# A change to a kernel

A Trainium2 kernel in raw Bass. Each change is traced through the code before it is run; then its result is given, and at the end why.

## The inputs

From the reference program:

~~~python
kernel_name = 'mk_decoder_postln_d1_seqx_r8_cc8c5e'
~~~

The reference program's inputs, by name, type and shape:

~~~text
x: float32 [32, 64, 256]
ctx_2048: float32 [32, 64, 256]
L0_attn_w_project: float32 [768, 256]
L0_attn_w_out: float32 [256, 256]
L0_xattn_Wq: float32 [64, 64]
L0_xattn_bq: float32 [64]
L0_xattn_Wk: float32 [64, 64]
L0_xattn_bk: float32 [64]
L0_xattn_Wv: float32 [64, 64]
L0_xattn_bv: float32 [64]
L0_xattn_Wo: float32 [64, 64]
L0_xattn_bo: float32 [64]
L0_ffn_w1: float32 [1024, 256]
L0_ffn_b1: float32 [1024]
L0_ffn_ln_g: float32 [1024]
L0_ffn_ln_b: float32 [1024]
L0_ffn_w2: float32 [256, 1024]
L0_ffn_b2: float32 [256]
~~~

## The kernel

This version passes the check below. Parts that the changes do not touch are left out, as marked.

~~~python
from contextlib import ExitStack
import numpy as np
import concourse.bass as bass
from concourse import mybir
ALU = mybir.AluOpType
ACT = mybir.ActivationFunctionType
AXL = mybir.AxisListType
F32 = mybir.dt.float32
BF16 = mybir.dt.bfloat16
P = 128
D = 256
NPAIR = 16
SEQ = 64
SH, SD = 16, 16
XH, XC = 8, 8
INNER = 1024
# ... lines 17 to 20 left out
HALF, HH = 64, XH // 2
ROW_M = 6 * XC
K_MAX, K_EXP = ROW_M, ROW_M + 2
XW = ("qA", "qB", "kA", "kB", "v", "o")
# ... lines 25 to 31 stand in the diff
        self.v = 2 * turn + off
        self.p = off % 2
        self.uses = turn + off // 2
        self.ring, self.rounds = off % 3, off // 3
        self.slot, self.laps = off % 4, off // 4
    def plus(self, n):
        return Pair(self.turn, self.off + n)
class Event:
    def __init__(self, sem, steps):
        self.sem, self.steps = sem, steps
    def at(self, pair, step):
        return self.steps * pair.v + step
def build_layer(nc, x, xT, ctx, wpT, woT, xW, xB, rows, w1T, w2T, attn_tables, rotary_tables, out):
    with ExitStack() as outer:
# ... lines 46 to 48 left out
        def bank(name, dt=F32):
            return es.enter_context(nc.psum_tensor(name, [P, 2048 // (2 if dt == BF16 else 4)], dt))
# ... lines 51 to 56 left out
        att_tab = sb("att_tab", [P, P + SEQ + 4])
# ... lines 58 to 70 left out
        row_tab = sb("row_tab", [P, SEQ + D + 3 * INNER])
# ... lines 72 to 75 left out
        wsum, wmean, winv = sb("wsum", [P, 2]), sb("wmean", [P, 2]), sb("winv", [P, 2])
# ... lines 77 to 81 left out
        US = sb("US", [P, 2, D])
        RD = sb("RD", [P, 16])
        AN = sb("AN", [P, 2, 2, SEQ])
# ... lines 85 to 87 left out
        g_b = [bank(f"g_b{n}") for n in range(2)]
        ln1 = event("ln1", 7)
        u_sb, ut_ps, u_nrm = event("u_sb", 2), event("ut_ps", 2), event("u_nrm", 4)
        at_ps, at_sb, xo_ps = event("at_ps"), event("at_sb"), event("xo_ps")
        ln2 = event("ln2", 7)
# ... lines 93 to 95 left out
        X = sb("X", [P, 2, D])
        XT = sb("XT", [P, 2, 2, P])
        C = sb("C", [P, 4, D])
        QK = sb("QK", [P, 4, P])
        KM = sb("KM", [P, 2, 4, P])
        VS = sb("VS", [P, D])
        VM = sb("VM", [P, 2, D])
        smax = sb("smax", [P, SH])
        SP = sb("SP", [P, SH, SEQ])
        ssum, srec = sb("ssum", [P, SH]), sb("srec", [P, SH])
        PT = sb("PT", [P, 8, P])
        AO = sb("AO", [P, 2, P])
        Y1, st1, mv1, rs1 = sb("Y1", [P, D]), sb("st1", [P, 6]), sb("mv1", [P, 2]), sb("rs1", [P, 3])
# ... lines 109 to 112 left out
        KA = sb("KA", [P, 6, HH, D], BF16)
        VA = sb("VA", [P, 2, 2, 2, XH, 32])
        MX = sb("MX", [P, 2, 2, HH, 2])
        MR = sb("MR", [64, P], BF16)
# ... lines 117 to 128 stand in the diff
        qk_ps, qk_sb, km = event("qk_ps"), event("qk_sb"), event("km", 2)
        vs_ps, vs_sb = event("vs_ps"), event("vs_sb", 3)
        crossed = sem("crossed")
        sc_ps, sc_sub = event("sc_ps"), event("sc_sub", 4)
        s_exp, s_sum, s_norm = event("s_exp", 2), event("s_sum", 2), event("s_norm")
        pt_ps, pt_sb = event("pt_ps", 2), event("pt_sb", 2)
        ao_ps, ao_sb, op_ps = event("ao_ps"), event("ao_sb"), event("op_ps")
# ... lines 136 to 146 left out
        s_wabs, s_wtot, s_wq = sem("s_wabs"), sem("s_wtot"), sem("s_wq")
# ... lines 148 to 151 left out
        def wait(eng, ev, pair, step):
            eng.wait_ge(ev.sem, ev.at(pair, step))
        def carry_wait():
            nc.vector.tensor_copy(unused[:], half[:])
        def real(pair):
            return 0 <= pair.v < NPAIR
        def has(pair, back):
            return not isinstance(pair.v, int) or pair.v >= back
        def tile_at(i, n):
            return i.plus(n // 16), n % 16
        def u_transpose(pe, i, b, ps):
            wait(pe, u_sb, i, b + 1)
            for u in range(2):
                for s4 in range(2):
                    q = 2 * u + s4
                    last = nc.tensor.transpose(ps[:, P * q:P * q + P], US[:, s4, P * u:P * u + P], ident)
            last.then_inc(ut_ps.sem, 1)
        def att_transpose(pe, i, ps):
            wait(pe, u_nrm, i, 4)
            for u in range(2):
                last = nc.tensor.transpose(ps[:, P * u:P * u + P], AN[:, u].rearrange("p b c -> p (b c)"), ident)
            last.then_inc(at_ps.sem, 1)
        def x_out_proj(pe, i, ps):
            wait(pe, at_sb, i, 1)
            nc.tensor.matmul(ps[:, 0:D], xw["o"], AT[:, :], start=True, stop=True).then_inc(xo_ps.sem, 1)
        def at_copy(act, i, g):
            wait(act, at_ps, i, 1)
            if has(i, 1):
                wait(act, xo_ps, i.plus(-1), 1)
            nc.scalar.activation(AT[:, :], g_b[g][:, 0:D], ACT.Identity, bias=xb["v"]).then_inc(at_sb.sem, 1)
        def square_sum(act, i):
            wait(act, ln2, i, 7)
            if has(i, 1):
                act.wait_ge(s_sq, i.v)
            nc.scalar.activation(sqs[:].unsqueeze(1), XALL[:, bass.ds(i.v, 1), :], ACT.Square,
                                 accum_out=sumsq[:, bass.ds(i.v, 1)]).then_inc(s_sq, 1)
        def u_norm(dve, i, b, g):
# ... lines 189 to 201 left out
        def norm2_stats(dve, i, g):
# ... lines 203 to 219 left out
        def rstd(pool, ev, i, mv, rs):
            wait(pool, ev, i, 3)
            nc.gpsimd.tensor_tensor(rs[:, 0:1], mv[:, 1:2], epsc[:], ALU.add).then_inc(ev.sem, 1)
            wait(pool, ev, i, 4)
            nc.gpsimd.tensor_tensor(rs[:, 1:2], rs[:, 0:1], half[:], ALU.pow).then_inc(ev.sem, 1)
            wait(pool, ev, i, 5)
            nc.gpsimd.tensor_scalar(rs[:, 2:3], mv[:, 0:1], rs[:, 1:2], -1.0, ALU.mult, ALU.mult).then_inc(ev.sem, 1)
        def bodies(eng, body):
            for k in range(-LEAD, NPAIR):
                body(Pair(0, k))
        @block.sync
        def _(sp):
            def load_x(a):
                if has(a, 2):
                    wait(sp, ln1, a.plus(-2), 1)
                sp.dma_start(X[:, a.p, :], x[bass.ds(a.v, 1)].rearrange("o p d -> (o p) d")).then_inc(ld_x[a.p], 16)
            def load_xT(a):
                if has(a, 2):
                    wait(sp, qk_ps, a.plus(-2), 1)
                    wait(sp, vs_ps, a.plus(-2), 1)
                sp.dma_start(XT[:, a.p], xT[bass.ds(a.v, 1)].rearrange("o p k t -> (o p) k t")).then_inc(ld_xT[a.p], 16)
            def load_c(j):
                if has(j, 4):
                    wait(sp, xv_ps, j.plus(-4), 1)
                    wait(sp, ro_ps["k"], j.plus(-4), 1)
                sp.dma_start(C[:, j.slot, :], ctx[bass.ds(j.v, 1)].rearrange("o p d -> (o p) d")).then_inc(ld_c[j.slot], 16)
            def store_parts(n, j):
                if has(j, 2):
                    sp.wait_ge(expand[n][j.plus(-2).ring], NEXPAND * (j.plus(-2).rounds + 1))
                wait(sp, split[n], j, 5)
                dst = parts_hbm[n][j.p].rearrange("t r x -> r t x")
                for slots, parts in (((0, 2), (0, 2)), ((2, 4), (1, 3))) if n == "q" else (((0, 3), (0, 3)), ((3, 4), (1, 2))):
                    sp.dma_start(dst[:, slice(*slots)], part[n][:, slice(*parts)]).then_inc(stored[n][j.p], 16)
# ... lines 253 to 258 stand in the diff
                    src = parts_hbm[n][j.p].rearrange("t (e c w) x -> e c t (w x)", e=2, c=XC)[e]
                    first = src[:, 0:1].broadcast_to([XC, 3, 2 * HH * D]) if n == "q" else src[:, 0:3]
                    for g, group in enumerate((first, src[:, 1:4])):
                        low = HALF * e + 3 * XC * g
                        sp.dma_start(dst[low:low + 3 * XC, 2 * j.ring:2 * j.ring + 2].rearrange("p b h x -> p (b h x)"),
                                     group).then_inc(expand[n][j.ring], 16)
            def cross_values(a):
                if has(a, 1):
                    wait(sp, ao_ps, a.plus(-1), 1)
                wait(sp, vs_sb, a, 1)
                for b in range(2):
                    src, dst = slice(SEQ * b, SEQ * b + SEQ), slice(SEQ - SEQ * b, 2 * SEQ - SEQ * b)
                    sp.dma_start(VM[dst, b].rearrange("p (j e f) -> p j e f", e=2, f=SD)[:, :, 1 - b],
                                 VS[src, :].rearrange("p (j e f) -> p j e f", e=2, f=SD)[:, :, 1 - b]).then_inc(crossed, 16)
            def max_rows(i, b):
                wait(sp, mt_sb, i, 2 * b + 2)
                for m in range(2):
                    sp.dma_start(QA[ROW_M + m:ROW_M + m + HALF + 1:HALF, 2 * i.ring + b].rearrange("e h (u t) -> e (h u) t", u=2),
                                 MR[32 * m:32 * m + 16, :]).then_inc(mrow[i.ring][b], 16)
            p0, p1, p2, p3 = (Pair(0, a) for a in range(4))
            sp.dma_start(wp[:], wpT.rearrange("(k p) n -> p k n", p=P)).then_inc(ld_wp, 16)
            load_xT(p0)
            sp.dma_start(att_tab[:], attn_tables).then_inc(ld_att, 16)
            load_c(p0)
            sp.dma_start(xw_all[:], xW).then_inc(ld_cross, 16)
            sp.dma_start(xb_all[:], xB).then_inc(ld_cross, 16)
            sp.dma_start(rot_tab[:], rotary_tables).then_inc(ld_cross, 16)
            load_xT(p1)
            load_x(p0)
            sp.dma_start(wout[:], woT.rearrange("(k p) n -> p k n", p=P)).then_inc(ld_cross, 16)
            load_c(p1)
# ... lines 290 to 322 stand in the diff
            last_read = {}
            def use(bank, ev, pair, step):
                if bank.name in last_read:
                    pe.wait_ge(*last_read[bank.name])
# ... lines 327 to 333 stand in the diff
                                                XT[:, a.p, k, :], start=k == 0, stop=k == 1)
# ... lines 335 to 347 stand in the diff
                    wait(pe, km, a, c + 1)
                    for r in range(2):
                        for b in range(2):
                            last = nc.tensor.matmul(g_b[r][SEQ * b:SEQ * b + SEQ, D * c:D * c + D],
                                                    QK[HALF * r:HALF * r + HALF, c, SEQ * b:SEQ * b + SEQ],
                                                    KM[HALF * r:HALF * r + HALF, c, :, SEQ * b:SEQ * b + SEQ],
                                                    start=False, stop=True, skip_group_check=True)
                last.then_inc(sc_ps.sem, 1)
# ... lines 356 to 369 stand in the diff
                for j in range(8):
                    for b in range(2):
                        col = P * (j // 4) + SEQ * b
                        last = nc.tensor.matmul(ps[32 * (j % 4):32 * (j % 4) + 32, col:col + SEQ],
                                                VM[:, b, 32 * j:32 * j + 32], PT[:, j, SEQ * b:SEQ * b + SEQ],
# ... lines 375 to 381 stand in the diff
                last.then_inc(op_ps.sem, 1)
            def rotary_proj(n, bank, j):
                pe.wait_ge(ld_cross, NCROSS)
                if n == "q":
                    wait(pe, ln1, j, 7)
# ... lines 387 to 390 left out
                ps = use(bank, ro_sb[n], j, 2)
                nc.tensor.matmul(ps[:, 0:D], xw[n + "A"], src, start=True, stop=True)
                nc.tensor.matmul(ps[:, D:2 * D], xw[n + "B"], src, start=True, stop=True).then_inc(ro_ps[n].sem, 1)
            def xv_proj(v):
                pe.wait_ge(ld_c[v.slot], 16 * (v.laps + 1))
                ps = use(g_b[1], xv_sb, v, 1)
                for s in range(2):
                    last = nc.tensor.matmul(ps[:, P * s:P * s + P], C[:, v.slot, P * s:P * s + P], xw["v"],
                                            start=True, stop=True)
                last.then_inc(xv_ps.sem, 1)
            def max_ready(i, n):
                if n == 0:
                    pe.wait_ge(expand["q"][i.ring], NEXPAND * (i.rounds + 1))
                    pe.wait_ge(expand["k"][i.ring], NEXPAND * (i.rounds + 1))
# ... lines 405 to 418 left out
            def max_transpose(i, b, g):
                ps = use(g_b[g], mt_sb, i, 2 * b + 2)
                wait(pe, mx_red, i, 8 * b + 8)
                nc.tensor.matmul(ps[0:16, 0:P], MX[:, b].rearrange("p e h u -> p (e h u)"), ident,
                                 start=True, stop=True).then_inc(mt_ps.sem, 1)
            def exp_ready(i, n):
                b = n // 8
                if n % 8 == 0:
                    pe.wait_ge(mrow[i.ring][b], NMROW * (i.rounds + 1))
                if has(i, 1) or n >= 2:
                    pe.wait_ge(e_sb.sem, 16 * i.v + n - 1)
            def exp_head(i, n, k):
                b, s4, sc, low = n // 8, (n // 4) % 2, (n // 2) % 2, HALF * (n % 2)
                h = 2 * s4 + k
                m = nc.tensor.matmul(e_b[n % 2][:, D * k:D * k + D],
                                     KA[low:low + K_EXP, 2 * i.ring + b, h, P * sc:P * sc + P],
                                     QA[low:low + K_EXP, 2 * i.ring + b, h, :], start=True, stop=True)
                if k == 1:
                    m.then_inc(e_ps.sem, 1)
            def pv_quad(i, m):
# ... lines 439 to 449 stand in the diff
            def weight_total(g):
                use(g_b[g], Event(s_wq, 0), Pair(0, 0), 1)
                pe.wait_ge(s_wabs, 2)
                pe.wait_ge(s_late, 4)
                nc.tensor.matmul(g_b[g][:, 0:2], ones[:], wsum[:], start=True, stop=True).then_inc(s_wtot, 1)
            pe.wait_ge(ld_wp, 16)
            pe.wait_ge(s_tab, 2)
            pe.wait_ge(s_init, NINIT)
            def body(i):
                prev, nxt, j, a = i.plus(-1), i.plus(1), i.plus(2), i.plus(3)
                for s in range(16):
# ... lines 461 to 468 left out
                        max_head(ahead, n, 1)
                    if real(i):
# ... lines 471 to 510 stand in the diff
        def _(act):
            def qk_copy(a):
                wait(act, qk_ps, a, 1)
# ... lines 514 to 533 stand in the diff
                for g in range(2):
                    wait(act, pt_ps, a, g + 1)
# ... lines 536 to 547 stand in the diff
                if b == 1 or has(i, 1):
                    act.wait_ge(mrow[before.ring][1 - b], NMROW * (before.rounds + 1))
                nc.scalar.activation(MR[0:16, :], g_b[g][0:16, 0:P], ACT.Copy, scale=-1.0).then_inc(mt_sb.sem, 1)
# ... lines 551 to 556 left out
            def u_copy(i, b):
                wait(act, pv, i, 4 * b + 4)
                if b == 1:
# ... lines 560 to 566 stand in the diff
            def xv_copy(v):
                wait(act, xv_ps, v, 1)
                if has(v, 2):
                    wait(act, pv, v.plus(-2), 8)
                act.wait_ge(s_ones, 1)
                nc.scalar.activation(VA[:, v.p].rearrange("p s b h c -> p (s b) h c")[:, :, :, 0:XC],
                                     g_b[1][:, 0:D].rearrange("p (q h c) -> p q h c", q=4, h=XH),
                                     ACT.Copy).then_inc(xv_sb.sem, 1)
            def weight_sum(k):
                act.wait_ge(ld_ffn, 48)
                nc.scalar.activation((w1q, w2q)[k][:].rearrange("p k n -> p (k n)"), (w1f, w2f)[k][:], ACT.Abs,
                                     accum_out=wsum[:, k:k + 1]).then_inc(s_wabs, 1)
            def weight_round(k):
                act.wait_ge(s_wq, 2)
                act.wait_ge(s_late, 4)
# ... lines 582 to 626 stand in the diff
            wait(pool, qk_sb, a, 1)
            for c in range(2):
                if has(a, 1):
                    wait(pool, sc_ps, a.plus(-1), 1)
                nc.gpsimd.tensor_tensor(KM[:, c], QK[:, 2 + c, :].unsqueeze(1).broadcast_to([P, 4, P]),
                                        kmask.unsqueeze(2).broadcast_to([P, 4, P]), ALU.mult).then_inc(km.sem, 1)
        def self_norm(eng, ops, a):
            wait(eng, s_sum, a, 2)
            ops.tensor_tensor(SP[:], SP[:], srec[:].unsqueeze(2).broadcast_to([P, SH, SEQ]),
                              ALU.mult).then_inc(s_norm.sem, 1)
        def split_parts(eng, ops, n, j):
# ... lines 638 to 640 left out
            ops.tensor_tensor(full[n][:], a, b, ALU.add).then_inc(ev.sem, 1)
            if has(j, 1):
                eng.wait_ge(stored[n][1 - j.p], NSTORE * (j.plus(-1).uses + 1))
            s0, s1, s2 = PART_SLOT[n]
            ops.tensor_tensor(part[n][:, s0, :], a, b, ALU.add).then_inc(ev.sem, 1)
# ... lines 646 to 649 left out
            wait(eng, ev, j, 4)
            ops.tensor_tensor(part[n][:, s2, :], full[n][:], part[n][:, s1, :], ALU.subtract).then_inc(ev.sem, 1)
# ... lines 652 to 665 stand in the diff
                                        smax[:].rearrange("p (c r k) -> p c r k", c=2, r=2)[:, :, r].unsqueeze(3)
                                        .broadcast_to([P, 2, 4, SEQ]), ALU.subtract).then_inc(sc_sub.sem, 1)
            def self_sum(a):
                wait(dve, s_exp, a, 2)
                if has(a, 1):
                    wait(dve, s_norm, a.plus(-1), 1)
                nc.vector.tensor_reduce(ssum[:], SP[:], AXL.X, ALU.add).then_inc(s_sum.sem, 1)
                wait(dve, s_sum, a, 1)
                nc.vector.reciprocal(srec[:], ssum[:]).then_inc(s_sum.sem, 1)
            def norm1_stats(a):
                wait(dve, op_ps, a, 1)
# ... lines 677 to 683 stand in the diff
                nc.vector.bn_aggr(mv1[:], st1[:]).then_inc(ln1.sem, 1)
            def rotate(n, bank, j):
# ... lines 686 to 688 left out
                for m, tab in ((0, cos), (1, sin)):
                    nc.vector.scalar_tensor_tensor(out=rot[n][:, m, :], in0=bank[:, D * m:D * m + D],
                                                   scalar=xb[n + "AB"[m]], in1=tab[:],
                                                   op0=ALU.add, op1=ALU.mult).then_inc(ro_sb[n].sem, 1)
            def max_tile(i, n):
# ... lines 694 to 697 left out
                nc.vector.tensor_reduce(MX[:, b, e, 2 * q:2 * q + 2, u],
                                        mx_b[n % 2][:, :].rearrange("p (e s) -> p e s", e=2),
                                        AXL.X, ALU.max).then_inc(mx_red.sem, 1)
            def mt_low(i, b, g):
                wait(dve, mt_sb, i, 2 * b + 1)
                nc.vector.scalar_tensor_tensor(out=MR[32:48, :], in0=g_b[g][0:16, 0:P], scalar=-1.0, in1=MR[0:16, :],
                                               op0=ALU.mult, op1=ALU.subtract).then_inc(mt_sb.sem, 1)
            def weight_clip(k, step):
# ... lines 706 to 709 left out
                else:
                    dve.wait_ge(s_wclip[k], 1)
# ... lines 712 to 722 stand in the diff
            def body(i):
                prev, nxt, j, a = i.plus(-1), i.plus(1), i.plus(2), i.plus(3)
                for s in range(16):
# ... lines 726 to 761 stand in the diff
            for t, v in ((epsc, EPS), (half, -0.5)):
                nc.gpsimd.memset(t[:], v).then_inc(s_init, 1)
            nc.gpsimd.memset(VM[:], 0.0).then_inc(s_init, 1)
            nc.gpsimd.memset(VA[:], 1.0).then_inc(s_ones, 1)
            for t, v in ((ones, 1.0), (halves, -0.5), (rnd, ROUND), (nrnd, -ROUND)):
# ... lines 767 to 772 stand in the diff
                    rstd(pool, ln1, j, mv1, rs1)
                if real(a):
# ... lines 775 to 787 stand in the diff
        qf, qb, qt_ps, qt_sb = event("qf"), event("qb"), event("qt_ps"), event("qt_sb")
        f_ps, f_sb, silu = event("f_ps"), event("f_sb"), event("silu")
        def at(i, n):
            return isinstance(i.v, int) and i.v == n
        def bodies1(eng, body):
            for t in range(5):
                body(Pair(0, t), [t - k >= 0 for k in range(4)])
            with eng.Fori(0, 5) as turn:
                body(Pair(turn, 5), [True] * 4)
                body(Pair(turn, 6), [True] * 4)
            for t in range(15, 19):
                body(Pair(0, t), [t - k < NPAIR for k in range(4)])
# ... lines 800 to 804 left out
        YB = sb("YB", [P, 2, INNER])
        t_b = [bank(f"t_b{n}", BF16) for n in range(2)]
        f_b = [es.enter_context(nc.psum_tensor(f"f_b{n}", [P, INNER], F32)) for n in range(2)]
# ... lines 808 to 1146 left out
~~~

## The check

Each version is built for the chip and then run in the instruction-level simulator with its race detector on. The run must end, and the outputs must be finite and agree with the reference within bounds. A version can fail by a data race, a semaphore race, a deadlock, NaN or inf, wrong values, a read of memory that it has not written, or a refusal by the build. The simulator fills memory that was never written with NaN and refuses most reads of bytes that still belong to an earlier tile. The race detector takes semaphore waits and drains, with what follows from them, as order. Queue order serves between TensorE's matmuls and transposes, except in the row-tile case below; on another engine it does not order a compute instruction's write after an earlier compute instruction's read, whatever the distance. It also counts as data races, when nothing orders them, two engines on one PSUM bank and 32-partition quadrant, reads included; two matmuls from different row tiles of one tiling mode into one bank and quadrant; and two Pool instructions in which different Q7 cores both read or both write the same 16 partitions, the cores being counted from each operand's start partition. A wait on an engine's compute instruction covers its earlier compute instructions. Most reads of SBUF or PSUM bytes last written under another tensor's name are refused, padding included.

## Change 1, to the kernel above

~~~diff
--- before.py
+++ after.py
@@ -25,7 +25,7 @@
 XBIAS = ("qA", "qB", "kA", "kB", "v", "o")
 ROTATED = XBIAS[0:4]
 AHEAD = 14
-LEAD = 4
+LEAD = 1
 class Pair:
     def __init__(self, turn, off):
         self.turn, self.off = turn, off
@@ -117,12 +117,13 @@
         PB = sb("PB", [P, 4, 2, D])
         mx_b = [bank(f"mx_b{n}") for n in range(2)]
         e_b = [bank(f"e_b{n}") for n in range(2)]
-        u_b = [bank(f"u_b{n}") for n in range(2)]
+        u_b = bank("u_b")
+        g_b.append(bank("g_b2"))
         ld_wp, ld_att, ld_cross, ld_ffn = sem("ld_wp"), sem("ld_att"), sem("ld_cross"), sem("ld_ffn")
         s_init, s_pad, s_tab = sem("s_init"), sem("s_pad"), sem("s_tab")
         NCROSS = 16 * 4
         s_ones, s_late = sem("s_ones"), sem("s_late")
-        NINIT, NPAD = 3, 2
+        NINIT, NPAD = 3, 6
         ld_x = [sem(f"ld_x{p}") for p in range(2)]
         ld_xT = [sem(f"ld_xT{p}") for p in range(2)]
         ld_c = [sem(f"ld_c{p}") for p in range(4)]
@@ -253,6 +254,8 @@
             def expand_rows(n, j):
                 if has(j, 3):
                     wait(sp, e_ps, j.plus(-3), 16)
+                elif n == "k":
+                    sp.wait_ge(s_pad, 2 * j.ring + 2)
                 sp.wait_ge(stored[n][j.p], NSTORE * (j.uses + 1))
                 dst = {"q": QA, "k": KA}[n]
                 for e in range(2):
@@ -290,33 +293,45 @@
             load_x(p1)
             load_c(p2)
             load_c(p3)
-            sp.wait_ge(s_pad, NPAD)
+            def prologue():
+                cross_values(p0)
+                store_parts("k", p0)
+                expand_rows("k", p0)
+                cross_values(p1)
+                load_x(p2)
+                load_xT(p2)
+                store_parts("q", p0)
+                expand_rows("q", p0)
+                load_xT(p3)
+                sp.dma_start(row_tab[:], rows.rearrange("(a n) -> a n", a=1).broadcast_to([P, SEQ + D + 3 * INNER])).then_inc(ld_ffn, 16)
+                store_parts("k", p1)
+                expand_rows("k", p1)
             def body(i):
-                j, a = i.plus(2), i.plus(3)
-                if real(j):
-                    expand_rows("k", j)
+                nxt, j, a = i.plus(1), i.plus(2), i.plus(3)
+                if i.v >= 1 and real(a):
+                    load_c(a)
                 if real(i):
                     max_rows(i, 1)
+                if real(a):
+                    cross_values(a)
                 if real(j):
                     store_parts("q", j)
+                if real(nxt):
+                    max_rows(nxt, 0)
+                if real(j):
                     expand_rows("q", j)
-                if i.v >= -3 and real(i.plus(5)):
+                if real(i.plus(4)):
+                    load_x(i.plus(4))
+                if real(a):
+                    store_parts("k", a)
+                if real(i.plus(5)):
                     load_xT(i.plus(5))
-                if i.v >= -2 and real(i.plus(4)):
-                    load_x(i.plus(4))
-                if i.v >= 0 and real(i.plus(4)):
-                    load_c(i.plus(4))
-                if i.v == -3:
-                    sp.dma_start(row_tab[:], rows.rearrange("(a n) -> a n", a=1).broadcast_to([P, SEQ + D + 3 * INNER])).then_inc(ld_ffn, 16)
                 if i.v == 0:
                     sp.dma_start(w1f[:].rearrange("p (k n) -> p k n", k=2), w1T.rearrange("(k p) n -> p k n", p=P)).then_inc(ld_ffn, 16)
                     sp.dma_start(w2f[:].rearrange("p (k n) -> p k n", k=8), w2T.rearrange("(k p) n -> p k n", p=P)).then_inc(ld_ffn, 16)
-                if real(i.plus(1)):
-                    max_rows(i.plus(1), 0)
                 if real(a):
-                    store_parts("k", a)
-                if real(i.plus(4)):
-                    cross_values(i.plus(4))
+                    expand_rows("k", a)
+            prologue()
             bodies(sp, body)
         @block.tensor
         def _(pe):
@@ -327,7 +342,8 @@
                 last_read[bank.name] = (ev.sem, ev.at(pair, step))
                 return bank
             def qk_proj(a):
-                ps = use(g_b[1], qk_sb, a, 1)
+                pe.wait_ge(ld_xT[a.p], 16 * (a.uses + 1))
+                ps = use(g_b[2], qk_sb, a, 1)
                 for c in range(4):
                     for k in range(2):
                         last = nc.tensor.matmul(ps[:, P * c:P * c + P], wp[:, k, P * c:P * c + P],
@@ -335,13 +351,13 @@
                 last.then_inc(qk_ps.sem, 1)
             def v_proj(a):
                 pe.wait_ge(ld_xT[a.p], 16 * (a.uses + 1))
-                ps = use(g_b[1], vs_sb, a, 3)
+                ps = use(g_b[0], vs_sb, a, 3)
                 for k in range(2):
                     last = nc.tensor.matmul(ps[:, 0:D], XT[:, a.p, k, :], wp[:, k, 2 * D:3 * D], start=k == 0, stop=k == 1)
                 last.then_inc(vs_ps.sem, 1)
             def scores(a):
                 for r in range(2):
-                    ps = use(g_b[r], sc_sub, a, 2 * r + 2)
+                    ps = use(g_b[r], sc_sub, a, 4 - r)
                     nc.tensor.matmul(ps[:, :], identb[:], maskb[:].rearrange("p h s -> p (h s)"),
                                      start=True, stop=False, skip_group_check=True)
                 for c in range(2):
@@ -356,14 +372,14 @@
             def transpose_p(a):
                 wait(pe, s_norm, a, 1)
                 for g in range(2):
-                    ps = use(g_b[1 - g], pt_sb, a, g + 1)
+                    ps = use(g_b[2 - g], pt_sb, a, g + 1)
                     for j in range(4):
                         h = 2 * (4 * g + j)
                         last = nc.tensor.transpose(ps[:, P * j:P * j + P],
                                                    SP[:, h:h + 2, :].rearrange("p h s -> p (h s)"), ident)
                     last.then_inc(pt_ps.sem, 1)
             def self_pv(a):
-                ps = use(g_b[1], ao_sb, a, 1)
+                ps = use(g_b[2], ao_sb, a, 1)
                 wait(pe, pt_sb, a, 2)
                 wait(pe, vs_sb, a, 3)
                 pe.wait_ge(crossed, 32 * (a.v + 1))
@@ -375,7 +391,7 @@
                                                 start=True, stop=True)
                 last.then_inc(ao_ps.sem, 1)
             def out_proj(a):
-                ps = use(g_b[0], ln1, a, 1)
+                ps = use(g_b[1], ln1, a, 1)
                 wait(pe, ao_sb, a, 1)
                 for c in range(2):
                     last = nc.tensor.matmul(ps[:, 0:D], AO[:, c, :], wout[:, c, :], start=c == 0, stop=c == 1)
@@ -439,11 +455,13 @@
                 b, s4, sc = m // 4, (m // 2) % 2, m % 2
                 if m % 4 == 0:
                     wait(pe, xv_sb, i, 1)
-                    if has(i, 1):
-                        wait(pe, u_sb, i.plus(-1), b + 1)
+                    if b == 1:
+                        wait(pe, u_sb, i, 1)
+                    elif has(i, 1):
+                        wait(pe, u_sb, i.plus(-1), 2)
                 wait(pe, e_sb, i, 2 * m + 2)
                 for j in range(4):
-                    last = nc.tensor.matmul(u_b[b][32 * j:32 * j + 32, D * s4:D * s4 + D],
+                    last = nc.tensor.matmul(u_b[32 * j:32 * j + 32, D * s4:D * s4 + D],
                                             VA[:, i.p, sc, b, 4 * s4 + j, :], PB[:, (2 * m + j % 2) % 4, j // 2, :],
                                             start=sc == 0, stop=sc == 1)
                 last.then_inc(pv.sem, 1)
@@ -471,40 +489,59 @@
                         exp_head(i, s, 1)
                     if s == 0 and real(prev):
                         pv_quad(prev, 7)
-                    if s == 0 and real(j):
-                        out_proj(j)
                     if s == 1 and real(a):
                         qk_proj(a)
-                    if s == 2 and real(prev):
-                        u_transpose(pe, prev, 1, use(g_b[0], u_nrm, prev, 4))
                     if s == 2 and real(i):
-                        max_transpose(i, 1, 1)
-                    if s == 3 and real(j):
-                        rotary_proj("q", g_b[0], j)
-                    if s == 4 and real(prev):
-                        att_transpose(pe, prev, use(g_b[1], at_sb, prev, 1))
-                    if s == 5 and real(a):
+                        max_transpose(i, 1, 0)
+                    if s == 2 and real(j):
+                        rotary_proj("q", g_b[1], j)
+                    if s == 3 and real(prev):
+                        u_transpose(pe, prev, 1, use(g_b[2], u_nrm, prev, 4))
+                    if s == 4 and real(a):
                         scores(a)
-                    if s == 7 and real(prev):
-                        x_out_proj(pe, prev, use(g_b[0], ln2, prev, 1))
+                    if s == 5 and real(prev):
+                        att_transpose(pe, prev, use(g_b[2], at_sb, prev, 1))
+                    if s == 7 and real(nxt):
+                        xv_proj(nxt)
+                    if s == 9 and real(a):
+                        rotary_proj("k", g_b[2], a)
+                    if s == 9 and real(prev):
+                        x_out_proj(pe, prev, use(g_b[1], ln2, prev, 1))
                     if s == 10 and real(nxt):
-                        max_transpose(nxt, 0, 1)
-                    if s == 10 and real(a):
-                        rotary_proj("k", g_b[0], a)
-                    if s == 12 and real(i):
-                        u_transpose(pe, i, 0, use(g_b[0], u_nrm, i, 2))
-                    if s == 12 and real(nxt):
-                        xv_proj(nxt)
+                        max_transpose(nxt, 0, 0)
+                    if s == 12 and real(i.plus(4)):
+                        v_proj(i.plus(4))
+                    if s == 12 and real(a):
+                        transpose_p(a)
+                    if s == 13 and real(i):
+                        u_transpose(pe, i, 0, use(g_b[1], u_nrm, i, 2))
                     if s == 13 and real(a):
-                        transpose_p(a)
+                        self_pv(a)
                     if s == 13 and i.v == 13:
-                        weight_total(1)
-                    if s == 14 and real(a):
-                        self_pv(a)
-                    if s == 15 and real(i.plus(4)):
-                        v_proj(i.plus(4))
+                        weight_total(2)
+                    if s == 15 and real(a):
+                        out_proj(a)
                     if s and s % 2 == 0 and real(i):
                         pv_quad(i, s // 2 - 1)
+            def prologue():
+                p0, p1, p2 = (Pair(0, n) for n in range(3))
+                v_proj(p0)
+                qk_proj(p0)
+                rotary_proj("k", g_b[2], p0)
+                scores(p0)
+                qk_proj(p1)
+                transpose_p(p0)
+                self_pv(p0)
+                v_proj(p1)
+                out_proj(p0)
+                scores(p1)
+                rotary_proj("q", g_b[2], p0)
+                rotary_proj("k", g_b[2], p1)
+                transpose_p(p1)
+                self_pv(p1)
+                out_proj(p1)
+                v_proj(p2)
+            prologue()
             bodies(pe, body)
             pv_quad(Pair(0, NPAIR - 1), 7)
         @block.scalar
@@ -514,20 +551,20 @@
                 if has(a, 1):
                     wait(act, sc_ps, a.plus(-1), 1)
                     wait(act, km, a.plus(-1), 2)
-                nc.scalar.activation(QK[:].rearrange("p c t -> p (c t)"), g_b[1][:, :], ACT.Copy).then_inc(qk_sb.sem, 1)
+                nc.scalar.activation(QK[:].rearrange("p c t -> p (c t)"), g_b[2][:, :], ACT.Copy).then_inc(qk_sb.sem, 1)
             def v_copy(a):
                 wait(act, vs_ps, a, 1)
                 if has(a, 1):
                     act.wait_ge(crossed, 32 * a.v)
                     wait(act, ao_ps, a.plus(-1), 1)
-                nc.scalar.activation(VS[:], g_b[1][:, 0:D], ACT.Copy).then_inc(vs_sb.sem, 1)
+                nc.scalar.activation(VS[:], g_b[0][:, 0:D], ACT.Copy).then_inc(vs_sb.sem, 1)
                 for b in range(2):
                     rows = slice(SEQ * b, SEQ * b + SEQ)
                     nc.scalar.activation(VM[rows, b].rearrange("p (j e f) -> p j e f", e=2, f=SD)[:, :, b],
-                                         g_b[1][rows, 0:D].rearrange("p (j e f) -> p j e f", e=2, f=SD)[:, :, b],
+                                         g_b[0][rows, 0:D].rearrange("p (j e f) -> p j e f", e=2, f=SD)[:, :, b],
                                          ACT.Copy).then_inc(vs_sb.sem, 1)
             def self_exp(a, r):
-                wait(act, sc_sub, a, 2 * r + 2)
+                wait(act, sc_sub, a, 4 - r)
                 part_r = SP[:].rearrange("p (c r k) s -> p c r (k s)", c=2, r=2)[:, :, r]
                 nc.scalar.activation(part_r, part_r, ACT.Exp, scale=SD ** -0.5).then_inc(s_exp.sem, 1)
             def pt_copy(a):
@@ -536,12 +573,12 @@
                     if has(a, 1):
                         wait(act, ao_ps, a.plus(-1), 1)
                     nc.scalar.activation(PT[:, 4 * g:4 * g + 4, :].rearrange("p j t -> p (j t)"),
-                                         g_b[1 - g][:, :], ACT.Copy).then_inc(pt_sb.sem, 1)
+                                         g_b[2 - g][:, :], ACT.Copy).then_inc(pt_sb.sem, 1)
             def ao_copy(a):
                 wait(act, ao_ps, a, 1)
                 if has(a, 1):
                     wait(act, op_ps, a.plus(-1), 1)
-                nc.scalar.activation(AO[:].rearrange("p c t -> p (c t)"), g_b[1][:, 0:D], ACT.Copy).then_inc(ao_sb.sem, 1)
+                nc.scalar.activation(AO[:].rearrange("p c t -> p (c t)"), g_b[2][:, 0:D], ACT.Copy).then_inc(ao_sb.sem, 1)
             def mt_copy(i, b, g):
                 wait(act, mt_ps, i, b + 1)
                 before = i.plus(b - 1)
@@ -560,7 +597,7 @@
                     wait(act, ut_ps, i, 1)
                 elif has(i, 1):
                     wait(act, ut_ps, i.plus(-1), 2)
-                nc.scalar.activation(US[:].rearrange("p s t -> p (s t)"), u_b[b][:, :], ACT.Copy).then_inc(u_sb.sem, 1)
+                nc.scalar.activation(US[:].rearrange("p s t -> p (s t)"), u_b[:, :], ACT.Copy).then_inc(u_sb.sem, 1)
             def norm1(a):
                 wait(act, ln1, a, 6)
                 nc.scalar.activation(XALL[:, a.v, :], Y1[:], ACT.Identity, bias=rs1[:, 2:3], scale=rs1[:, 1:2]).then_inc(ln1.sem, 1)
@@ -582,45 +619,61 @@
                 nc.scalar.activation((w1f, w2f)[k][:], (w1f, w2f)[k][:], ACT.Identity, bias=rnd[:],
                                      scale=winv[:, k:k + 1]).then_inc(s_wround, 1)
             act.wait_ge(s_init, NINIT)
+            def prologue():
+                p0, p1, p2 = (Pair(0, n) for n in range(3))
+                v_copy(p0)
+                qk_copy(p0)
+                self_exp(p0, 1)
+                self_exp(p0, 0)
+                qk_copy(p1)
+                pt_copy(p0)
+                ao_copy(p0)
+                v_copy(p1)
+                self_exp(p1, 1)
+                self_exp(p1, 0)
+                norm1(p0)
+                pt_copy(p1)
+                ao_copy(p1)
+                v_copy(p2)
             def body(i):
-                prev, nxt, a = i.plus(-1), i.plus(1), i.plus(3)
+                prev, nxt, j, a = i.plus(-1), i.plus(1), i.plus(2), i.plus(3)
                 for s in range(16):
                     if real(i):
                         exp_tile(i, s)
                     if s == 0 and real(prev):
                         u_copy(prev, 1)
-                    if s == 1 and real(a):
+                    if s == 0 and real(j):
+                        norm1(j)
+                    if s == 0 and real(a):
                         qk_copy(a)
-                    if s == 2 and real(i):
-                        mt_copy(i, 1, 1)
-                    if s == 2 and real(i.plus(2)):
-                        norm1(i.plus(2))
-                    if s == 4 and real(prev):
-                        at_copy(act, prev, 1)
+                    if s == 1 and real(i):
+                        mt_copy(i, 1, 0)
+                    if s == 5 and real(prev):
+                        at_copy(act, prev, 2)
+                    if s == 7 and real(nxt):
+                        xv_copy(nxt)
                     if s == 7 and real(a):
+                        self_exp(a, 1)
                         self_exp(a, 0)
-                    if s == 9 and real(a):
-                        self_exp(a, 1)
-                    if s == 10 and real(i):
+                    if s == 8 and real(i):
                         u_copy(i, 0)
-                    if s == 10 and real(nxt):
-                        mt_copy(nxt, 0, 1)
-                    if s == 11 and real(prev):
+                    if s == 9 and real(nxt):
+                        mt_copy(nxt, 0, 0)
+                    if s == 12 and real(a):
+                        pt_copy(a)
+                    if s == 13 and real(prev):
                         norm2(act, prev)
-                    if s == 12 and real(nxt):
-                        xv_copy(nxt)
                     if s == 13 and real(a):
-                        pt_copy(a)
-                    if s == 14 and real(a):
                         ao_copy(a)
-                    if s == 14 and real(prev):
-                        square_sum(act, prev)
                     if s == 15 and real(i.plus(4)):
                         v_copy(i.plus(4))
+                    if s == 15 and real(prev):
+                        square_sum(act, prev)
                     if i.v == 13 and s in (7, 9):
                         weight_sum((s - 7) // 2)
                     if i.v == 14 and s in (1, 3):
                         weight_round((s - 1) // 2)
+            prologue()
             bodies(act, body)
             u_copy(Pair(0, NPAIR - 1), 1)
         def k_mask(pool, a):
@@ -652,14 +705,14 @@
         @block.vector
         def _(dve):
             def row_max(a, r):
-                if r == 0:
+                if r == 1:
                     wait(dve, sc_ps, a, 1)
                 nc.vector.tensor_reduce(smax[:].rearrange("p (c r k) -> p c r k", c=2, r=2)[:, :, r],
                                         g_b[r][:, :].rearrange("p (c k s) -> p c k s", c=2, s=SEQ),
                                         AXL.X, ALU.max).then_inc(sc_sub.sem, 1)
             def minus_max(a, r):
-                wait(dve, sc_sub, a, 2 * r + 1)
-                if r == 0 and has(a, 1):
+                wait(dve, sc_sub, a, 2 - r)
+                if r == 1 and has(a, 1):
                     wait(dve, pt_ps, a.plus(-1), 2)
                 nc.vector.tensor_tensor(SP[:].rearrange("p (c r k) s -> p c r k s", c=2, r=2)[:, :, r],
                                         g_b[r][:, :].rearrange("p (c k s) -> p c k s", c=2, s=SEQ),
@@ -677,7 +730,7 @@
                 dve.wait_ge(ld_x[a.p], 16 * (a.uses + 1))
                 if has(a, 1):
                     wait(dve, ln1, a.plus(-1), 7)
-                nc.vector.tensor_tensor(Y1[:], g_b[0][:, 0:D], X[:, a.p, :], ALU.add).then_inc(ln1.sem, 1)
+                nc.vector.tensor_tensor(Y1[:], g_b[1][:, 0:D], X[:, a.p, :], ALU.add).then_inc(ln1.sem, 1)
                 wait(dve, ln1, a, 1)
                 nc.vector.bn_stats(st1[:], Y1[:]).then_inc(ln1.sem, 1)
                 wait(dve, ln1, a, 2)
@@ -712,11 +765,13 @@
                     nc.vector.tensor_scalar(q[:].rearrange("p k n -> p (k n)"), w[:], -1.0, None, ALU.max).then_inc(s_wclip[k], 1)
             def weight_scale():
                 dve.wait_ge(s_wtot, 1)
-                nc.vector.tensor_scalar(wmean[:], g_b[1][:, 0:2], 1.0 / (D * INNER), 1e-5, ALU.mult, ALU.max).then_inc(s_wq, 1)
+                nc.vector.tensor_scalar(wmean[:], g_b[2][:, 0:2], 1.0 / (D * INNER), 1e-5, ALU.mult, ALU.max).then_inc(s_wq, 1)
                 dve.wait_ge(s_wq, 1)
                 nc.vector.reciprocal(winv[:], wmean[:]).then_inc(s_wq, 1)
-            for e in range(2):
-                nc.vector.memset(KA[HALF * e + 32:HALF * e + 64].rearrange("p a h t -> p (a h t)"), 1.0).then_inc(s_pad, 1)
+            def ones_rows(r):
+                for e in range(2):
+                    nc.vector.memset(KA[HALF * e + 32:HALF * e + 64, 2 * r:2 * r + 2].rearrange("p a h t -> p (a h t)"),
+                                     1.0).then_inc(s_pad, 1)
             dve.wait_ge(ld_att, 16)
             nc.vector.tensor_copy(identb[:], ident).then_inc(s_tab, 1)
             nc.vector.tensor_copy(maskb[:], mask.unsqueeze(1).broadcast_to([P, 8, SEQ])).then_inc(s_tab, 1)
@@ -726,36 +781,59 @@
                     ahead, n = tile_at(i, s + AHEAD)
                     if real(ahead):
                         max_tile(ahead, n)
-                    if s == 0 and real(j):
-                        norm1_stats(j)
-                    if s == 2 and real(prev):
-                        u_norm(dve, prev, 1, 0)
-                    if s == 3 and real(i):
-                        mt_low(i, 1, 1)
-                    if s == 3 and real(j):
-                        rotate("q", g_b[0], j)
-                    if s in (5, 7) and real(a):
-                        row_max(a, (s - 5) // 2)
-                    if s in (6, 8) and real(a):
-                        minus_max(a, (s - 6) // 2)
-                    if s == 9 and real(prev):
-                        norm2_stats(dve, prev, 0)
+                    if s == 2 and real(i):
+                        mt_low(i, 1, 0)
+                    if s == 2 and real(j):
+                        rotate("q", g_b[1], j)
+                    if s == 3 and real(prev):
+                        u_norm(dve, prev, 1, 2)
+                    if s == 4 and real(a):
+                        row_max(a, 1)
+                        row_max(a, 0)
+                        minus_max(a, 1)
+                    if s == 7 and real(a):
+                        minus_max(a, 0)
+                    if s == 9 and real(a):
+                        self_sum(a)
+                    if s == 10 and real(nxt):
+                        mt_low(nxt, 0, 0)
                     if s == 10 and real(a):
-                        self_sum(a)
-                    if s == 11 and real(nxt):
-                        mt_low(nxt, 0, 1)
-                    if s == 11 and real(a):
-                        rotate("k", g_b[0], a)
-                    if s == 12 and real(i):
-                        u_norm(dve, i, 0, 0)
+                        rotate("k", g_b[2], a)
+                    if s == 10 and real(prev):
+                        norm2_stats(dve, prev, 1)
+                    if s == 13 and real(i):
+                        u_norm(dve, i, 0, 1)
                     if s == 14 and real(prev):
                         norm2_max(dve, prev)
+                    if s == 15 and real(a):
+                        norm1_stats(a)
                     if s == 14 and i.v == 13:
                         weight_scale()
                     if s in (5, 9) and i.v == 14:
                         weight_clip(0, s // 4 - 1)
                     if s in (3, 7) and i.v == 15:
                         weight_clip(1, s // 4)
+            def prologue():
+                p0, p1 = Pair(0, 0), Pair(0, 1)
+                ones_rows(0)
+                row_max(p0, 1)
+                row_max(p0, 0)
+                rotate("k", g_b[2], p0)
+                minus_max(p0, 1)
+                minus_max(p0, 0)
+                ones_rows(1)
+                self_sum(p0)
+                row_max(p1, 1)
+                row_max(p1, 0)
+                norm1_stats(p0)
+                minus_max(p1, 1)
+                minus_max(p1, 0)
+                rotate("q", g_b[2], p0)
+                self_sum(p1)
+                rotate("k", g_b[2], p1)
+                ones_rows(2)
+                norm1_stats(p1)
+            prologue()
             bodies(dve, body)
         @block.gpsimd
         def _(pool):
@@ -767,6 +845,16 @@
                 nc.gpsimd.memset(t[:], v).then_inc(s_late, 1)
             pool.wait_ge(ld_att, 16)
             pool.wait_ge(s_init, NINIT)
+            def prologue():
+                p0, p1 = Pair(0, 0), Pair(0, 1)
+                k_mask(pool, p0)
+                split_parts(pool, nc.gpsimd, "k", p0)
+                self_norm(pool, nc.gpsimd, p0)
+                k_mask(pool, p1)
+                rstd(pool, ln1, p0, mv1, rs1)
+                split_parts(pool, nc.gpsimd, "q", p0)
+                self_norm(pool, nc.gpsimd, p1)
+                split_parts(pool, nc.gpsimd, "k", p1)
             def body(i):
                 prev, j, a = i.plus(-1), i.plus(2), i.plus(3)
                 if real(j):
@@ -775,13 +863,16 @@
                     k_mask(pool, a)
                 if real(j):
                     split_parts(pool, nc.gpsimd, "q", j)
+                if real(a):
+                    self_norm(pool, nc.gpsimd, a)
                 if real(prev):
                     rstd(pool, ln2, prev, mv2, rs2)
                 if real(a):
-                    self_norm(pool, nc.gpsimd, a)
                     split_parts(pool, nc.gpsimd, "k", a)
+            prologue()
             bodies(pool, body)
         phase_a.close()
+        g_b.pop()
         es = outer
         H = sb("H", [P, NPAIR, INNER])
         s_st, s_pow = sem("s_st"), sem("s_pow")
~~~

### Trace

1. The diff, in order.
- `LEAD` 4→1: bodies run for v = -1..15.
- Banks: `u_b` 2→1, new `g_b2`; `NPAD` 2→6.
- SP `expand_rows` waits `s_pad` for "k" when v < 3. SP gets a prologue and a reordered body.
- PE: `qk_proj` moves to g2 with an `ld_xT` wait, `v_proj` to g0, `transpose_p` to g2/g1, `self_pv` to g2, `out_proj` to g1. `scores` records `sc_sub` 4-r. `pv_quad` waits `u_sb` for one `u_b`. New schedule and prologue.
- ACT: the same banks in the copies, `self_exp` waits 4-r, prologue.
- DVE: r=1 goes before r=0 in the `sc_sub` steps, `norm1_stats` reads g1, `ones_rows` per ring, prologue.
- Pool: prologue, with `self_norm` moved before `rstd(ln2)`.
- `g_b.pop()` after `phase_a.close()`.

2. PSUM space. Before: g 2, mx 2, e 2, u 2, which makes 8. After: 3+2+2+1 = 8. The next phase has g 2, `t_b` 2 and `f_b` 2×2 banks, again 8. The Trainium skill's PSUM page gives 8 banks of 2 KiB per partition, so this fits. `g_b.pop()` removes only the bank opened in the closed phase.

3. Coverage of pairs under LEAD 1. At i=-1: nxt=0, j=1, a=2, i+4=3, i+5=4. The prologue does qk, scores, self_pv and out_proj for 0 and 1; the body starts at a=2. `v_proj` is done for 0..2, and the body starts at 3. Rotary q is done for 0, and the body starts at j=1. `load_xT` covers 0..3 and then 4; `load_x` covers 0..2 and then 3; `load_c` covers 0..3 and then 4 at i=1. No pair is skipped or doubled.

4. Does `ones_rows(r)` race with the K rows? The memset covers rows 32..63 of each half, slots 2r, 2r+1. The "k" expansion writes rows 0..47. `sp.wait_ge(s_pad, 2 * j.ring + 2)` gives 2, 4, 6 for pairs 0, 1, 2, and DVE posts two increments per ring in that order. PE reads rows 48 and 49 after `expand["k"]`, which follows that wait. Closed.

5. `sc_sub` renumbering. For v=0: `row_max(1)` →1, `row_max(0)` →2, `minus_max(1)` waits 2-1=1 and →3, `minus_max(0)` waits 2 and →4. `self_exp(1)` waits 3 and `self_exp(0)` waits 4. `use(g_b[r], sc_sub, a, 4 - r)` gives g0→4, g1→3, the last reads of each bank. Consistent.

6. One `u_b`: can b=1 matmuls overwrite before the b=0 copy? `pv_quad` m=4 waits `u_sb` (i,1); m=0 waits `u_sb` (i-1,2). `u_copy(i,0)` waits `pv` (i,4) and sits at ACT s=8. Its quad m=3 is issued at PE s=8, and m=4 at s=10. `exp_ready` for heads up to s=10 waits `e_sb` 16v+9, which comes from `exp_tile` 8, issued before the copy at s=8. No cycle appears there.

7. PE prologue, run by hand with `last_read`:
- `v_proj(p0)` g0, record vs_sb 3.
- `qk_proj(p0)` g2, record qk_sb 1.
- `rotary_proj("k", p0)` g2 waits qk_sb 1, record ro_sb k 2.
- `scores(p0)` g0 waits vs_sb 3, record sc_sub 4; g1 is fresh here, record sc_sub 3. Posts sc_ps=1.
- `qk_proj(p1)` g2 waits ro_sb k 2.
- `transpose_p(p0)` waits s_norm 1; g2 waits qk_sb 2, g1 waits sc_sub 3; g1 record pt_sb 2.
- `self_pv(p0)` g2 waits pt_sb 1, record ao_sb 1.
- `v_proj(p1)` g0 waits sc_sub 4, record vs_sb 6.
- `out_proj(p0)`: `ps = use(g_b[1], ln1, a, 1)` waits pt_sb 2 and records (ln1, 7·0+1 = 1). Posts op_ps=1.
- `scores(p1)`: r=0 waits vs_sb 6; r=1 calls `use(g_b[1], sc_sub, a, 3)`, which runs `pe.wait_ge(*last_read[bank.name])` = ln1 ≥ 1.

8. Who raises ln1 to 1 and when? The first increment comes from `norm1_stats(p0)`: `nc.vector.tensor_tensor(Y1[:], g_b[1][:, 0:D], X[:, a.p, :], ALU.add).then_inc(ln1.sem, 1)`. The other ln1 writers wait for more: `rstd` waits 3 and norm1 waits 6. So DVE must reach `norm1_stats(p0)`.

9. DVE prologue order: ones_rows(0), row_max(p0,1), row_max(p0,0), rotate k p0, minus_max p0 twice, ones_rows(1), self_sum(p0), `row_max(p1, 1)`, `row_max(p1, 0)`, `norm1_stats(p0)`. Is there a way past `row_max(p1, 1)`? With r == 1 it runs `wait(dve, sc_ps, a, 1)`: sc_ps ≥ 1·1+1 = 2. The second sc_ps increment is `last.then_inc(sc_ps.sem, 1)` at the end of `scores(p1)`.

10. The two together: PE in `scores(p1)` holds for ln1 ≥ 1, which DVE posts only after `row_max(p1,1)`. DVE holds there for sc_ps ≥ 2, which PE posts only after that hold. Could queue reordering help? The Trainium skill's TensorE page lets only weight loads be pulled ahead and keeps matmuls in program order; VectorE is strict FIFO. Semaphore waits are taken in the stream. Neither side can pass.

11. Is the cycle actually reached? Pair 0 needs qk_copy, `k_mask`, self_exp, self_norm and pt_copy. ACT order: v_copy, qk_copy, self_exp 1, 0, qk_copy(p1), pt_copy, ao_copy, v_copy(p1). v_copy(p1) waits crossed 32, which SP posts from `cross_values(p0)`. qk_copy(p1) waits sc_ps 1 and km 2, both met. Pool runs k_mask, split k, self_norm p0. `split_parts("k", p0)` needs rotate k p0, which DVE issues before self_sum and which depends only on initial loads. Everything up to `out_proj(p0)` completes.

12. Remaining places: in the body, scores(a) at s=4 follows `rotary_proj("q")` on g1 at s=2, whose own `use` already waited for ln1 (1,1) from out_proj. There DVE runs `norm1_stats(a)` at s=15, before the next body's `row_max`. The cycle belongs to the prologue alone.

13. Weighing: bank counts, `sc_sub` numbers, padding waits and `u_b` waits hold, and no earlier unordered access showed up in the printed lines. The PE/DVE cycle at the first `scores(p1)` is certain on every schedule, before any output. The forecast is a run that stops with PE on ln1 and DVE on sc_ps.

Verdict before the run: it deadlocks (chance of passing: 2 in 100).

### Result

The version deadlocked.

~~~text
DeadlockException: Deadlock detected!
simulate(): machine quiescent with 56 timeline(s) still parked — deadlock:
  core 0 I-4601: parked on SemWait { wait: SyncWait { sync_type: semaphore, id: 134, ant_name: Some("sc_sub"), wait_mode: sem_ge_imm, wait_value: Some(7), wait_reg: None }, receive_overhead_ns: 8 }
  core 0 I-6135: parked on SemWait { wait: SyncWait { sync_type: semaphore, id: 133, ant_name: Some("sc_ps"), wait_mode: sem_ge_imm, wait_value: Some(2), wait_reg: None }, receive_overhead_ns: 7 }
  core 0 I-734: parked on SemWait { wait: SyncWait { sync_type: semaphore, id: 100, ant_name: Some("ln1"), wait_mode: sem_ge_imm, wait_value: Some(1), wait_reg: None }, receive_overhead_ns: 29 }
[cut]
~~~

## Trying a fix

Steps 7 to 10 found it. `sc_ps` 2 is DVE's `row_max(p1, 1)`, `sc_sub` 7 is ACT's `self_exp(p1, 1)`; `ln1` 1 fits PE's `scores(p1)` or SP's `load_x(p2)`. The list is cut. `norm1_stats(p0)` must precede `row_max(p1, 1)`; `out_proj(p0)` already precedes `scores(p1)`.

~~~diff
--- before.py
+++ after.py
@@ -824,7 +824,7 @@
                 ones_rows(1)
                 self_sum(p0)
+                norm1_stats(p0)
                 row_max(p1, 1)
                 row_max(p1, 0)
-                norm1_stats(p0)
                 minus_max(p1, 1)
                 minus_max(p1, 0)
~~~

`norm1_stats(p0)` needs `op_ps` 1 and `ld_x[0]`, and neither needs a pair 1 step of DVE, so `ln1` reaches 1, `scores(p1)` runs and `sc_ps` reaches 2. The overwrite of `smax` stays ordered, because `v_proj(p1)` waits `sc_sub` 4 before `scores(p1)`. No count or space changes. The rest of the prologue and the body showed no second cycle by hand; a race hidden behind the early stop, or one in left-out lines, remains the risk. Chance of passing: 83 in 100.

The patched version passed the check.

The pass confirms that reaching `norm1_stats(p0)` first ends the deadlock, and that nothing printed later in the prologue or the bodies hid a second fault for the simulator; the patched version was not run on a chip. The patch cures the fault and adds no wait. It gives up no overlap of `row_max(p1, 1)` with the `Y1` add, since `scores(p1)` already waits for that add.

## Why change 1 failed

The rule comes from the code's own waits: a bank's last reader must not sit, in its engine's queue, behind a wait for that bank's next contents. In the starting kernel DVE ran `norm1_stats(j)` at s == 0, before `row_max` at s 5, and PE used g_b[0] in the matching order.

A chip would hang too (not run): the Trainium skill's hang guide lists unsatisfiable semaphore waits as a cause.

The trace in hindsight. The forecast was right, and steps 7 to 10 decided it. One clause of step 11 is false: rotate k p0 does not depend only on initial loads. `rotary_proj("k", p0)` waits for qk_sb 1 on g_b[2], as step 7 says, and DVE issues the rotate behind `row_max(p0, 1)`, which waits sc_ps ≥ 1. Both waits are met, so the conclusion of step 11 stands; the parked sc_sub ≥ 7, which already belongs to pair 1, agrees with it. The pass of the patched version, which differs only in the place of `norm1_stats(p0)`, settles for the simulator the checks in steps 2 to 6 and 12.

To carry over. When a prologue or a body is ordered by hand for several engines and a PSUM bank is reused, match each recorded last reader on PE against the other engine's issue order: the reader of the old contents must not be queued behind a wait for the bank's next contents.
